# A change to a kernel

A Trainium2 kernel in raw Bass. Each change is traced through the code before it is run; then its result is given, and at the end why.

## The inputs

The reference program's inputs, by name, type and shape:

~~~text
L0_attn_a_x: float32 [32, 256, 128]
L0_attn_a_Wq: float32 [128, 128]
L0_attn_a_Wk: float32 [128, 128]
L0_attn_a_Wq2: float32 [128, 128]
L0_attn_a_Wk2: float32 [128, 128]
L0_attn_a_Wv: float32 [128, 128]
L0_attn_a_Wproj: float32 [128, 128]
L0_attn_b_W_charge: float32 [1, 128]
L0_attn_b_b_charge: float32 [1]
L0_attn_b_W_shell: float32 [64, 128]
L0_attn_b_b_shell: float32 [64]
L0_attn_b_omega: float32 [32, 64]
L0_attn_b_rff_bias: float32 [32]
L0_attn_b_W_combine: float32 [64, 320]
L0_attn_b_W_v: float32 [128, 128]
L0_attn_b_b_v: float32 [128]
L0_attn_b_W_out: float32 [128, 128]
L0_attn_b_b_out: float32 [128]
L0_attn_b_log_temp: float32 []
L0_ffn_centroids: float32 [8, 128]
L0_ffn_ln_g: float32 [128]
L0_ffn_ln_b: float32 [128]
L0_ffn_w1: float32 [8, 128, 512]
L0_ffn_b1: float32 [8, 512]
L0_ffn_w2: float32 [8, 512, 128]
L0_ffn_b2: float32 [8, 128]
~~~

## The kernel

This version passes the check below. Parts that the changes do not touch are left out, as marked.

~~~python
import math
from contextlib import ExitStack
import concourse.bass as bass
from concourse import mybir
F32 = mybir.dt.float32
BF16 = mybir.dt.bfloat16
I32 = mybir.dt.int32
U32 = mybir.dt.uint32
U16 = mybir.dt.uint16
ALU = mybir.AluOpType
ACT = mybir.ActivationFunctionType
AX = mybir.AxisListType
P = 128
D = 128
B, T = 32, 256
TOKENS = B * T
# ... lines 17 to 20 left out
E = 8
CAP = TOKENS // E
F = 512
FC = F // P
SLOTS = CAP // P
# ... lines 26 to 32 left out
CANDS = 15
# ... lines 34 to 40 left out
def wait_apart(eng, semaphore, value, passed):
    eng.wait_ge(semaphore, value)
    eng.sem_inc(passed, 1)
# ... lines 44 to 58 left out
def build(nc, d):
    with ExitStack() as whole:
        def keep(name, shape, dt=F32):
            return whole.enter_context(nc.sbuf_tensor(name, shape, dt))
        k = {
# ... lines 64 to 68 left out
            "high_key": keep("high_key", [P, E, TILES], U16),
            "low_key": keep("low_key", [P, E, TILES], U16),
# ... lines 71 to 77 left out
            "place": keep("place", [P, 2 * SLOTS, TILES], BF16),
            "eighth": keep("eighth", [P, 2 * SLOTS, TILES], BF16),
# ... lines 80 to 98 left out
        k["scores"] = keep("scores", [P, E, TILES])
        norm_rows = nc.dram_tensor("norm_rows", (TOKENS, WIDTH), F32, kind="Internal").ap()
        ffn_rows = nc.dram_tensor("ffn_rows", (TOKENS, D), F32, kind="Internal").ap()
        b2_parts = nc.dram_tensor("b2_parts", (3, E * D), BF16, kind="Internal").ap()
        phase(nc, attention_a, d, k)
        phase(nc, normalise_for_experts, d, k, norm_rows, 0)
        phase(nc, experts, d, k, norm_rows, ffn_rows, b2_parts, 0)
        phase(nc, attention_b, d, k, ffn_rows)
# ... lines 107 to 110 left out
def load_constants(sp, d, k, cent_cleared):
# ... lines 112 to 114 left out
    sp.dma_start(k["cent"][:, 0:E], d["centroids_t"]).then_inc(k["norm_consts"], 16)
    for name in ("digits", "weight", "before", "lanes", "place", "eighth"):
        sp.dma_start(k[name][:], d["c_" + name]).then_inc(k["consts"], 16)
    def wide(name, n):
        return d[name].rearrange("(a b) -> a b", a=1).broadcast_to([P, n])
    w_all, b_all = k["w_all"], k["b_all"]
    for dst, src in ((w_all[:, 0:SHELL], d["w_shell_t"]), (w_all[:, SHELL:SHELL + 1], d["w_charge_t"]),
# ... lines 122 to 126 left out
                     (k["temp"][:], d["L0_attn_b_log_temp"].broadcast_to([P, 1])), (k["decay"][:], d["c_decay"]),
# ... lines 128 to 130 left out
def attention_a(nc, sem, d, k):
# ... lines 132 to 135 left out
    GROUPS = [(0, 1, 0), (1, 1, 0), (0, 1, 1), (1, 1, 1), (0, 0, 0), (0, 0, 1)]
    LAG = 3
    DIAGONAL = [n for n, (keys, queries, half) in enumerate(GROUPS) if keys == queries]
# ... lines 139 to 143 left out
    with ExitStack() as ctx:
# ... lines 145 to 222 left out
        def at(n, count=1):
            return slice(n, n + count) if isinstance(n, int) else bass.ds(n, count)
        def later(g):
            return not isinstance(g, int) or g > 0
        with nc.Block() as block:
# ... lines 228 to 236 left out
            def _(pool):
# ... lines 238 to 246 left out
                def mask(g, n):
                    for b in range(2):
                        pool.wait_ge(patt_done, 2 * (STEPS * g + n) + b + 1)
                        pool.tensor_tensor(patt[n % LAG][:, b, :, :], patt[n % LAG][:, b, :, :], causal[:, None, :].broadcast_to([P, 4, P]),
# ... lines 251 to 356 left out
            def _(dve):
# ... lines 358 to 388 left out
                def rotate(g, t):
# ... lines 390 to 393 left out
                    dve.tensor_tensor(straight[:, t, :, :], src, rope[:, t, 0, None, :].broadcast_to([P, 4 * H, DH]),
                                      ALU.mult).then_inc(terms_done, 1)
                    for a in range(2):
                        here, there = slice(a * DH // 2, (a + 1) * DH // 2), slice((1 - a) * DH // 2, (2 - a) * DH // 2)
                        dve.tensor_tensor(crossed[:, t, :, there], src[:, :, here], rope[:, t, 1, None, here].broadcast_to([P, 4 * H, DH // 2]),
# ... lines 399 to 441 left out
            def _(pe):
                pe.wait_ge(ident_loaded, 16)
                pe.wait_ge(qk_loaded, 16 * 5)
                def turn_xn(g):
# ... lines 446 to 450 left out
                    for t in range(PER):
                        mm = pe.transpose(p_misc[:, t * P:(t + 1) * P], xn[:, t, :], k["ident"][:])
                    mm.then_inc(xt_done, 1)
                def projection(g, t):
# ... lines 455 to 459 left out
                    for c in range(4):
                        mm = pe.matmul(p_turn[32 * c:32 * c + 32, :], xn_t[:, t * P + 32 * c:t * P + 32 * c + 32],
                                       w_qk[:].rearrange("p s q n e -> p (s q n e)"), start=True, stop=True)
                    mm.then_inc(proj_done, 1)
                def values(g):
# ... lines 465 to 467 left out
                    for t in range(PER):
                        for c in range(4):
                            mm = pe.matmul(p_misc[32 * c:32 * c + 32, T + t * P:T + (t + 1) * P],
                                           xn_t[:, t * P + 32 * c:t * P + 32 * c + 32], w_v[:], start=True, stop=True)
                    mm.then_inc(v_done, 1)
                def turn_side(g, side):
# ... lines 474 to 476 left out
                    for half in range(HALVES):
                        for t in range(PER):
                            at_col = (half * PER + t) * P
                            mm = pe.transpose(p_turn[:, at_col:at_col + P], roped[:, t, side, half, :], k["ident"][:])
                    mm.then_inc(turned, 1)
                def scores(g, par, n):
                    keys, queries, half = GROUPS[n]
# ... lines 484 to 489 left out
                    for kind in range(KINDS):
                        for b in range(2):
# ... lines 492 to 495 left out
                            pe.matmul(out[:], k_t[par][rows, half, keys * P:(keys + 1) * P],
                                      q_t[par][rows, half, :, queries * P:(queries + 1) * P],
                                      start=True, stop=True).then_inc(second_done if kind else first_done, 1)
                def z(g, par, n):
                    keys, queries, half = GROUPS[n]
# ... lines 501 to 508 left out
                    for b in range(2):
                        for c in range(4):
                            h = 4 * (2 * half + b) + c
                            begins = n in (0, 4) and b == 0
                            ends = n in (3, 5) and b == 1
                            mm = pe.matmul(p_z[32 * c:32 * c + 32, queries * P:(queries + 1) * P], v[par][:, keys, 32 * h:32 * h + 32],
                                           patt[n % LAG][:, b, c, :], start=begins, stop=ends)
                    mm.then_inc(z_done, 1)
                def output(g):
                    pe.wait_ge(z_copied, g + 1)
                    pe.wait_ge(v_copied, PER * min(g + 3, B) if isinstance(g, int) else PER * g + 3 * PER)
                    for t in range(PER):
                        for c in range(4):
                            mm = pe.matmul(p_misc[32 * c:32 * c + 32, t * P:(t + 1) * P], z_t[:, t * P + 32 * c:t * P + 32 * c + 32],
                                           w_proj[:], start=True, stop=True)
                    mm.then_inc(y_done, 1)
# ... lines 525 to 565 left out
def normalise_for_experts(nc, sem, d, k, norm_rows, layer):
    tag = f"n{layer}"
    steps = TILES // GROUP
    NB = 4
    with ExitStack() as ctx:
# ... lines 571 to 618 left out
        def at(n, count=1):
            return slice(n, n + count) if isinstance(n, int) else bass.ds(n, count)
        with nc.Block() as block:
# ... lines 622 to 654 left out
            def _(dve):
# ... lines 656 to 682 left out
                def place(g, par):
                    dve.wait_ge(scores_turned, g + 3)
                    dve.tensor_scalar(scores[:, :, at(GROUP * g, GROUP)], p_sct[par][:, 0:P].rearrange("p (j e) -> p e j", j=GROUP)[:, 0:E, :],
# ... lines 686 to 701 left out
            def _(pe):
                pe.wait_ge(k["norm_consts"], 16 * 3)
                def turn_rows(g, b):
                    pe.wait_ge(norm_done, GROUP * g + GROUP)
                    pe.wait_ge(copied, g + 1)
                    for j in range(GROUP):
                        mm = pe.transpose(p_t[b % 2][:, j * P:(j + 1) * P], norm[b % NB][:, j, 0:D], k["ident"][:])
                    mm.then_inc(turned, 1)
# ... lines 710 to 715 left out
                def turn(g, b, i):
# ... lines 717 to 720 left out
                    for j in range(GROUP):
                        mm = pe.matmul(p_sc[b % 2][32 * j:32 * j + 32, 0:P], k["cent"][:], norm_t[b % 2][:, j, :], start=True, stop=True)
                    mm.then_inc(scored, 1)
# ... lines 724 to 751 left out
def experts(nc, sem, d, k, norm_rows, ffn_rows, b2_parts, layer):
    tag = f"e{layer}"
    per = TILES // CHUNKS
    SPAN = TILES // 8
# ... lines 756 to 758 left out
    with ExitStack() as ctx:
# ... lines 760 to 763 left out
        digits, weight, before = k["digits"], k["weight"], k["before"]
        lanes, place, eighth, consts = k["lanes"], k["place"], k["eighth"], k["consts"]
        ones = sb("ones", [P, P], BF16)
# ... lines 767 to 779 left out
        high_limit = sb("high_limit", [P, 1])
        low_limit = sb("low_limit", [P, 1])
        higher = sb("higher", [P, TILES], BF16)
        level = sb("level", [P, TILES], BF16)
        above = sb("above", [P, TILES], BF16)
        equal = sb("equal", [P, TILES], BF16)
        sure = sb("sure", [P, 1])
        rank = sb("rank", [P, TILES])
        within = sb("within", [P, TILES])
        chosen = [sb(f"chosen{i}", [P, TILES], BF16) for i in range(2)]
        order = sb("order", [P, TILES])
        slot = sb("slot", [P, TILES])
        rounded = sb("rounded", [P, TILES])
        low_b = sb("low_b", [P, TILES], BF16)
        high_b = sb("high_b", [P, TILES], BF16)
        lane_of = sb("lane_of", [P, CHUNKS, LOW, per], BF16)
        sixteenth = sb("sixteenth", [P, HIGH, TILES], BF16)
        tile_is = sb("tile_is", [P, HIGH, TILES], BF16)
        tile_of = sb("tile_of", [P, 2, HIGH, TILES], BF16)
        quarters = sb("quarters", [P, LOW])
        fold = sb("fold", [P, 2, 2, SLOTS])
        tok_hi = sb("tok_hi", [P, SLOTS])
        flip = sb("flip", [P, E - 1, TILES], I32)
        key = sb("key", [P, E - 1, TILES], I32)
        index = [sb(f"index{i}", [P, SLOTS], U32) for i in range(4)]
        w1 = [sb(f"w1_{i}", [P, F]) for i in range(2)]
        w2 = [sb(f"w2_{i}", [P, FC, D]) for i in range(2)]
        b1 = [sb(f"b1_{i}", [P, FC]) for i in range(2)]
        b2_raw = sb("b2_raw", [P, E])
        b2_split = sb("b2_split", [P, 3, E], BF16)
        b2_left = [sb(f"b2_left{i}", [P, E]) for i in range(2)]
        b2_rows = sb("b2_rows", [3, E, D], BF16)
        rows = [sb(f"rows{i}", [P, SLOTS, WIDTH]) for i in range(2)]
        rows_t = sb("rows_t", [P, CAP])
        hid = sb("hid", [P, FC, CAP])
        yb = [sb(f"yb{i}", [P, SLOTS, D]) for i in range(2)]
        p_cnt = ps("p_cnt")
        p_rank = ps("p_rank")
        p_list = ps("p_list")
        p_t = ps("p_t")
        p_h = [ps(f"p_h{i}") for i in range(2)]
        p_y = [ps(f"p_y{i}") for i in range(2)]
        p_part = p_list[:, 2 * TILES:2 * TILES + LOW]
        p_idx = p_list[:, 2 * TILES + LOW:2 * TILES + LOW + 2 * SLOTS]
        added_back = sem(f"rows_back_{tag}")
        b2_loaded = sem(f"b2_loaded_{tag}")
        b2_step = sem(f"b2_step_{tag}")
        b2_stored = sem(f"b2_stored_{tag}")
        b2_back = sem(f"b2_back_{tag}")
        wl = [sem(f"expert_loaded{i}_{tag}") for i in range(2)]
        reached = sem(f"reached_{tag}")
        counted = sem(f"counted_{tag}")
        sv = sem(f"search_step_{tag}")
        lv = sem(f"list_step_{tag}")
        marked = sem(f"marked_{tag}")
        ranked = sem(f"ranked_{tag}")
        chosen_done = sem(f"chosen_{tag}")
        chosen_ranked = sem(f"chosen_ranked_{tag}")
        lanes_done = sem(f"lanes_done_{tag}")
        tiles_done = sem(f"tiles_done_{tag}")
        parts_done = sem(f"parts_done_{tag}")
        parts_copied = sem(f"parts_copied_{tag}")
        listed = sem(f"listed_{tag}")
        index_done = sem(f"index_done_{tag}")
        gathered = [[sem(f"gathered_{h}_{i}_{tag}") for i in range(2)] for h in range(2)]
        rt_done = sem(f"rows_turned_{tag}")
        rt_copied = sem(f"rows_t_copied_{tag}")
        up_done = sem(f"up_done_{tag}")
        gelu_done = sem(f"gelu_done_{tag}")
        down_done = sem(f"down_done_{tag}")
        y_copied = sem(f"y_copied_{tag}")
        scattered = [sem(f"scattered{i}_{tag}") for i in range(2)]
        wait_passed = sem(f"passed_{tag}")
        keyed = sem(f"keyed_{tag}")
        set_late = sem(f"set_late_{tag}")
        def plan(eng, turn):
            for e in range(E + 2):
                turn(e, e % 2, e // 2)
        def does(e):
            if not isinstance(e, int):
                return True, (e - 1,), True
            lists = () if e == 0 or e > E - 1 else (e - 1,) if e < E - 1 else (e - 1, e)
            return e < E - 1, lists, e >= 2
        def list_of(l, par):
            return index[l % 4]
# ... lines 865 to 870 left out
        with nc.Block() as block:
            @block.sync
            def _(sp):
                def turn(e, par, half):
                    if isinstance(e, int) and e >= E:
                        return
                    at = bass.ds(e, 1) if not isinstance(e, int) else slice(e, e + 1)
                    w1_src = d["L0_ffn_w1"][at, :, :].rearrange("a p f -> (a p) f")
                    w2_src = d["L0_ffn_w2"][at, :, :].rearrange("a (p c) n -> (a p) c n", c=FC)
                    b1_src = d["L0_ffn_b1"][at, :].rearrange("a (p c) -> (a p) c", c=FC)
                    if not isinstance(e, int) or e > 1:
                        sp.wait_ge(y_copied, 2 * e - 2)
                    sp.dma_start(w1[par][:], w1_src).then_inc(wl[par], 16)
                    sp.dma_start(w2[par][:], w2_src).then_inc(wl[par], 16)
                    sp.dma_start(b1[par][:], b1_src).then_inc(wl[par], 16)
                if layer == 0:
                    sp.dma_start(b2_raw[:], d["L0_ffn_b2"].rearrange("e (a j) -> (e a) j", j=E)).then_inc(b2_loaded, 16)
                    sp.wait_ge(b2_step, SPLITS)
                    for part in range(3):
                        sp.dma_start(b2_parts[part, :].rearrange("(a j) -> a j", j=E), b2_split[:, part, :]).then_inc(b2_stored, 16)
                    sp.wait_ge(b2_stored, 16 * 3)
                sp.dma_start(b2_rows[:], b2_parts.rearrange("a (e n) -> a e n", n=D)).then_inc(b2_back, 16)
                plan(sp, turn)
            @block.vector
            def _(dve):
                dve.wait_ge(consts, 16 * 6)
                dve.memset(ones[:], 1.0).then_inc(sv, 1)
                dve.memset(avail[:], 1.0).then_inc(sv, 1)
                dve.tensor_copy(first_cand[:], digits[:, HALF, :, None].broadcast_to([P, CANDS, WIDE])).then_inc(sv, 1)
                dve.memset(count[:, 0:1], float(CAP)).then_inc(sv, 1)
                dve.memset(worth[:, 0, 0:1], 0.0).then_inc(sv, 1)
                dve.tensor_copy(worth[:, :, 1:], weight[:, HALF:PASSES, None].broadcast_to([P, HALF, CANDS])).then_inc(sv, 1)
                late_link = Chain(dve, set_late)
                key_link = Chain(dve, keyed)
                others = k["scores"][:, 1:E, :].bitcast(I32)
                def fold_half(half):
                    dve.tensor_reduce(fold[:, half, :, :], k["ident"][:].rearrange("p (c k h s) -> p h k s c", c=4, k=2, h=2)[:, half, :, :, :],
                                      AX.X, ALU.add).then_inc(set_late, 1)
                def sets_late():
                    return [[lambda: late_link(dve.tensor_copy(table[:], digits[:, HALF:PASSES, :, None].broadcast_to([P, HALF, CANDS, WIDE])))],
# ... lines 911 to 915 left out
                            [lambda: key_link(dve.tensor_copy(k["high_key"][:, 1:E, :], flip[:])),
                             lambda: late_link(dve.tensor_scalar(sixteenth[:, 0:SLOTS, :], eighth[:, 0:SLOTS, :], float(LOW), None, ALU.mult))],
                            [lambda: key_link(dve.tensor_scalar(flip[:], key[:], 0xffff, None, ALU.bitwise_and)),
                             lambda: late_link(dve.tensor_scalar(sixteenth[:, SLOTS:HIGH, :], eighth[:, 0:SLOTS, :], float(LOW), float(LOW * SLOTS),
                                                                 ALU.mult, ALU.add))],
                            [lambda: key_link(dve.tensor_copy(k["low_key"][:, 1:E, :], flip[:]))],
                            [lambda: fold_half(0), lambda: fold_half(1)]]
                dve.wait_ge(sv, SETUP)
                def listing(l, par):
# ... lines 925 to 937 left out
                    def tiles_are():
                        link(dve.tensor_tensor(tile_is[:], high_b[:, None, :].broadcast_to([P, HIGH, TILES]), sixteenth[:],
                                               ALU.is_equal))
                    def tiles():
                        if not isinstance(l, int) or l > 0:
                            dve.wait_ge(listed, l)
                        for kind in range(2):
                            dve.tensor_tensor(tile_of[:, kind, :, :], tile_is[:], place[:, kind * SLOTS, None, :].broadcast_to([P, HIGH, TILES]),
                                              ALU.mult).then_inc(tiles_done, 1)
                    def lane_chunk(c):
                        if c == 0 and (not isinstance(l, int) or l > 0):
                            dve.wait_ge(listed, l)
                        for n in (2 * c, 2 * c + 1):
                            dve.tensor_tensor(lane_of[:, n, :, :], low_b[:, None, n * per:(n + 1) * per].broadcast_to([P, LOW, per]),
                                              lanes[:, 0:LOW, :], ALU.is_equal).then_inc(lanes_done, 1)
                    def copy_parts():
                        dve.wait_ge(parts_done, l + 1)
                        dve.tensor_copy(quarters[:], p_part).then_inc(parts_copied, 1)
                    def result():
                        dve.wait_ge(listed, l + 1)
                        if l >= 4:
                            dve.wait_ge(scattered[l % 2], 16 * SLOTS * (l // 2 - 1))
                        dve.tensor_scalar(tok_hi[:], p_idx[:, 0:SLOTS], float(P), None, ALU.mult).then_inc(index_done, 1)
                        dve.wait_ge(index_done, 2 * l + 1)
                        dve.tensor_tensor(list_of(l, par)[:], tok_hi[:], p_idx[:, SLOTS:2 * SLOTS], ALU.add).then_inc(index_done, 1)
                        assert done[0] == LIST_LINKS, done
                    return slots, parts, tiles_are, tiles, lane_chunk, copy_parts, result
                def turn(e, par, half):
                    seek, lists, _ = does(e)
                    done = [0]
                    def link(ins):
                        done[0] += 1
                        ins.then_inc(sv, 1)
                        dve.wait_ge(sv, SETUP + SEARCH_LINKS * e + done[0])
                    def note(ins):
                        done[0] += 1
                        ins.then_inc(sv, 1)
                    def add_back(c, h):
                        dve.wait_ge(down_done, 2 * c + h + 1)
# ... lines 977 to 986 stand in the diff
                        dve.tensor_scalar(chosen[par][:], avail[:], 0.0, None, ALU.is_gt).then_inc(chosen_done, 1)
                        for l in lists:
                            if l != lists[0]:
                                add_back(e - 3, 1)
                            slots, parts, tiles_are, tiles, lane_chunk, copy_parts, result = listing(l, l % 2)
                            slots(), parts()
                            if l == lists[0]:
                                add_back(e - 3, 0)
                            tiles_are(), tiles()
                            for c in range(CHUNKS // 2):
                                lane_chunk(c)
                            copy_parts(), result()
                        return
                    windows = [[] for _ in range(PASSES)] if e else sets_late()
                    if lists:
                        slots, parts, tiles_are, tiles, lane_chunk, copy_parts, result = listing(lists[0], 1 - par)
                        chunks = [lambda c=c: lane_chunk(c) for c in range(CHUNKS // 2)]
                        windows = [[slots, parts], [tiles_are, chunks[0]], [tiles], chunks[1:3], [chunks[3]], [copy_parts], [result], []]
                    if e >= 3:
                        windows[0].insert(0, lambda: add_back(e - 3, 0))
                        windows[2].append(lambda: add_back(e - 3, 1))
                    low_key = k["low_key"][:, at, :].rearrange("p a n -> p (a n)")
                    link(dve.tensor_tensor(high_of[:], k["high_key"][:, at, :].rearrange("p a n -> p (a n)"), avail[:], ALU.mult))
                    for n in range(PASSES):
                        j, low = n % HALF, n >= HALF
                        c = (cand if j else first_cand)[:, :, None, :].broadcast_to([P, CANDS, TILES // 2 // WIDE, WIDE])
                        keys = low_of if low else high_of
                        for part in range(2):
                            mine = keys[:, part * TILES // 2:(part + 1) * TILES // 2].rearrange("p (a n w) -> p a n w", a=1, w=WIDE)
                            dve.tensor_tensor(reach[:, part, :, :].rearrange("p c (n w) -> p c n w", w=WIDE),
                                              mine.broadcast_to([P, CANDS, TILES // 2 // WIDE, WIDE]), c, ALU.is_ge).then_inc(reached, 1)
                        if n == HALF:
                            note(dve.tensor_scalar(level[:], high_of[:], high_limit[:, 0:1], None, ALU.is_equal))
                        for piece in windows[n]:
                            piece()
                        dve.wait_ge(counted, PASSES * e + n + 1)
                        link(dve.tensor_reduce(count[:, 1:], p_cnt[:, 0:SPAN * CANDS].rearrange("p (c n) -> p c n", c=CANDS), AX.X, ALU.add))
                        reached_to = worth[:, j + 1, 0:1] if j + 1 < HALF else (low_limit if low else high_limit)[:]
# ... lines 1025 to 1030 left out
                            link(dve.scalar_tensor_tensor(level_key[:], high_of[:], high_limit[:, 0:1], low_key, ALU.is_equal, ALU.mult))
                            link(dve.scalar_tensor_tensor(low_of[:], higher[:], 65535.0, level_key[:], ALU.mult, ALU.add))
                    dve.scalar_tensor_tensor(equal[:], low_key, low_limit[:, 0:1], level[:], ALU.is_equal, ALU.mult).then_inc(marked, 1)
                    link(dve.scalar_tensor_tensor(above[:], low_of[:], low_limit[:, 0:1], higher[:], ALU.is_gt, ALU.max,
                                                  accum_out=sure[:]))
                    assert done[0] == MARK_LINKS, done
                    dve.wait_ge(ranked, e + 1)
                    link(dve.tensor_tensor_scan(rank[:], ones_f[:, 0:TILES], p_rank[:, 0:TILES], 0.0, ALU.mult, ALU.add))
                    link(dve.scalar_tensor_tensor(within[:], rank[:], float(CAP), equal[:], ALU.is_lt, ALU.mult))
                    dve.tensor_tensor(chosen[par][:], within[:], above[:], ALU.add).then_inc(chosen_done, 1)
                    dve.wait_ge(chosen_done, e + 1)
                    link(dve.tensor_tensor(avail[:], avail[:], chosen[par][:], ALU.subtract))
                    assert done[0] == SEARCH_LINKS, done
                plan(dve, turn)
            @block.tensor
            def _(pe):
                pe.wait_ge(consts, 16 * 6)
                pe.wait_ge(sv, SETUP)
                def turn(e, par, half):
                    seek, lists, compute = does(e)
                    c = e - 2
                    rest = compute and (not isinstance(e, int) or c > 0)
                    def turn_rows(h):
                        if h == 0:
                            pe.wait_ge(wl[par], 48 * half)
                        pe.wait_ge(gathered[h][par], 16 * SLOTS // 2 * half)
                        if not isinstance(e, int) or c > 0 or h > 0:
                            pe.wait_ge(rt_copied, 2 * c + h)
                        for j in range(4):
                            mm = pe.transpose(p_t[:, j * P:(j + 1) * P], rows[par][:, 4 * h + j, 0:D], k["ident"][:])
                        mm.then_inc(rt_done, 1)
                    def up(m):
                        f, h = m % FC, m // FC
                        pe.wait_ge(rt_copied, 2 * c + h + 1)
                        if m >= 2:
                            pe.wait_ge(gelu_done, 8 * c + m - 1)
                        pe.matmul(p_h[m % 2][:], w1[par][:, f:F:FC], rows_t[:, h * 512:(h + 1) * 512],
                                  start=True, stop=True).then_inc(up_done, 1)
                    def down(t, c=c, par=par):
# ... lines 1070 to 1083 stand in the diff
                        if n == 0:
                            pe.wait_ge(tiles_done, 2 * l + 2)
                        for j in range(2 * per):
                            t = 2 * n * per + j
                            c = j % 4
                            mm = pe.matmul(p_part[32 * c:32 * c + 32, :], tile_of[:, :, :, t].rearrange("p k h -> p (k h)"),
                                           lane_of[:, t // per, :, t % per], start=(t < 4), stop=(t >= TILES - 4))
                        if n == CHUNKS // 2 - 1:
                            mm.then_inc(parts_done, 1)
                    def list_fold(l):
                        pe.wait_ge(parts_copied, l + 1)
                        for half in range(2):
                            mm = pe.matmul(p_idx[64 * half:64 * half + 64, :], quarters[:], fold[:, half, :, :].rearrange("p k s -> p (k s)"),
                                           start=True, stop=True)
                        mm.then_inc(listed, 1)
                    def rank_chosen(l, lpar):
                        pe.wait_ge(chosen_done, l + 1)
                        if not isinstance(l, int) or l > 0:
                            pe.wait_ge(index_done, 2 * l)
                        pe.matmul(p_list[:, 0:TILES], ones[:], chosen[lpar][:], start=True, stop=False)
                        pe.matmul(p_list[:, 0:TILES], before[:], chosen[lpar][:], start=False, stop=False)
                        pe.matmul(p_list[:, 1:TILES], minus_before[:], chosen[lpar][:, 0:TILES - 1], start=False, stop=True).then_inc(chosen_ranked, 1)
                    pieces = [[] for _ in range(PASSES + 2)]
                    turned = [lambda h=h: turn_rows(h) for h in range(2)] if compute else []
                    ups = [lambda m=m: up(m) for m in range(8)] if compute else []
                    downs = [lambda t=t: down(t) for t in range(SLOTS)] if compute else []
                    late = [lambda t=t: down(t, c - 1, 1 - par) for t in range(5, SLOTS)] if rest else []
                    if compute:
                        pieces = [turned[0:1] + late, ups[0:2] + turned[1:2] + ups[2:3], ups[3:6], ups[6:7], ups[7:8], downs[0:1],
                                  downs[1:2], downs[2:3], downs[3:4], downs[4:5]]
                    if isinstance(e, int) and e >= E:
                        pieces[0] = late[0:1] + turned[0:1] + late[1:2] + turned[1:2] + late[2:3]
                        pieces[1] = ups[0:3]
                    if isinstance(e, int) and e == E + 1:
                        pieces.append(downs[5:8])
                    if not seek:
                        for n, piece in enumerate(sum(pieces, [])):
# ... lines 1121 to 1134 stand in the diff
                    if lists:
                        l = lists[0]
                        for n, chunks in ((3, (0, 1, 2)), (4, (3,))):
                            pieces[n] = pieces[n] + [lambda q=q: list_chunk(l, q) for q in chunks]
                        pieces[5] = [lambda: list_fold(l)] + pieces[5]
                    for n in range(PASSES):
                        for q in range(TILES // SPAN):
                            if q % 4 == 0:
                                pe.wait_ge(reached, 2 * PASSES * e + 2 * n + q // 4 + 1)
                            mm = pe.matmul(p_cnt[:, 0:SPAN * CANDS], ones[:],
                                           reach[:, q // 4, :, (q % 4) * SPAN:(q % 4 + 1) * SPAN],
                                           start=(q == 0), stop=(q == TILES // SPAN - 1))
                        mm.then_inc(counted, 1)
                        if not compute:
                            for _ in range(3):
                                pe.matmul(p_h[0][:], ones[:], lanes[:, 0:LOW, :].rearrange("p a n -> p (a n)"), start=True, stop=True)
                        for piece in pieces[n]:
                            piece()
                    if e == 0:
                        pe.wait_ge(set_late, LATE)
                    pe.wait_ge(marked, e + 1)
                    pe.matmul(p_rank[:, 0:TILES], ones[:], equal[:], start=True, stop=False)
                    pe.matmul(p_rank[:, 0:TILES], before[:], equal[:], start=False, stop=False)
                    pe.matmul(p_rank[:, 1:TILES], minus_before[:], equal[:, 0:TILES - 1], start=False, stop=False)
                    pe.wait_ge(sv, SETUP + SEARCH_LINKS * e + MARK_LINKS)
                    pe.matmul(p_rank[:, 0:1], ones_f[:], sure[:, 0:1], start=False, stop=True).then_inc(ranked, 1)
                    for piece in pieces[PASSES]:
                        piece()
                    rank_chosen(e, par)
                    for piece in pieces[PASSES + 1]:
                        piece()
                plan(pe, turn)
            @block.scalar
            def _(act):
                act.wait_ge(k["norm_consts"], 16 * 3)
                def turn(e, par, half):
                    _, _, compute = does(e)
                    if not compute:
# ... lines 1173 to 1181 left out
                    def gelu(m):
                        f, h = m % FC, m // FC
                        act.wait_ge(up_done, 8 * c + m + 1)
                        if later:
                            act.wait_ge(down_done, 2 * c)
                        act.wait_ge(wl[par], 48 * half)
                        act.activation(hid[:, f, h * 512:(h + 1) * 512], p_h[m % 2][:], ACT.Gelu_apprx_tanh,
                                       bias=b1[par][:, f:f + 1]).then_inc(gelu_done, 1)
                    def bring_back():
                        if c >= 2:
                            act.wait_ge(scattered[par], 16 * SLOTS * (c // 2))
                        for j in range(SLOTS):
                            act.activation(yb[par][:, j, :], rows[par][:, j, 0:D], ACT.Identity, bias=rows[par][:, j, D + 1:D + 2],
                                           scale=rows[par][:, j, D:D + 1]).then_inc(added_back, 1)
# ... lines 1196 to 1198 left out
                    copy_rows(1)
                    for m in range(2, 8):
                        gelu(m)
                    bring_back()
                plan(act, turn)
            @block.gpsimd
            def _(pool):
                pool.wait_ge(consts, 16 * 6)
                if layer == 0:
                    link = Chain(pool, b2_step)
                    pool.wait_ge(b2_loaded, 16)
                    link(pool.tensor_copy(b2_split[:, 0, :], b2_raw[:]))
                    link(pool.tensor_tensor(b2_left[0][:], b2_raw[:], b2_split[:, 0, :], ALU.subtract))
                    link(pool.tensor_copy(b2_split[:, 1, :], b2_left[0][:]))
                    link(pool.tensor_tensor(b2_left[1][:], b2_left[0][:], b2_split[:, 1, :], ALU.subtract))
                    link(pool.tensor_copy(b2_split[:, 2, :], b2_left[1][:]))
                def gather(l, lpar):
                    if not isinstance(l, int) or l > 1:
                        pool.wait_ge(rt_done, 2 * l - 2)
                        pool.wait_ge(added_back, SLOTS * (l - 1))
                    wait_apart(pool, index_done, 2 * l + 2, wait_passed)
                    for j in range(SLOTS):
                        pool.indirect_dma_start(rows[lpar][:, j, :], None, norm_rows,
                                                bass.IndirectOffsetOnAxis(ap=list_of(l, lpar)[:, j:j + 1], axis=0)).then_inc(gathered[j // 4][lpar], 16)
                def scatter(c, par, half, h):
                    part = slice(h * SLOTS // 2, (h + 1) * SLOTS // 2)
                    wait_apart(pool, y_copied, 2 * c + h + 1, wait_passed)
                    for j in range(part.start, part.stop):
                        pool.indirect_dma_start(ffn_rows, bass.IndirectOffsetOnAxis(ap=list_of(c, par)[:, j:j + 1], axis=0),
                                                yb[par][:, j, :], None).then_inc(scattered[par], 16)
                def turn(e, par, half):
                    _, lists, compute = does(e)
                    last = len(lists) > 1
                    if compute and (not isinstance(e, int) or e > 2):
                        for h in range(2):
                            scatter(e - 3, 1 - par, half, h)
                            if last:
                                gather(lists[h], lists[h] % 2)
# ... lines 1237 to 1244 stand in the diff
def attention_b(nc, sem, d, k, rows_dram):
    W = FEAT + D
    TURN = 2 * PI
    KC = 3
    steps = TILES // GROUP
    LOADS = (0, 4, 8) + tuple(range(16, TILES + 1, 8))
    EDGES = (0, 4, 8, 16, 32, 48, TILES)
    SHARES = len(EDGES) - 1
    EARLY = steps // 2
    PARTS = ((0, TILES // 2), (TILES // 2, 3 * TILES // 4), (3 * TILES // 4, TILES))
    HEAD = 3
    def share(tile):
        return next(q for q in range(SHARES) if tile < EDGES[q + 1])
    with ExitStack() as ctx:
        def sb(name, shape, dt=F32):
            return ctx.enter_context(nc.sbuf_tensor(f"{name}_ab", shape, dt))
        def ps(name):
            return ctx.enter_context(nc.psum_tensor(f"{name}_ab", [P, 512], F32))
        w_all, w_shell, omega_t, b_shell = k["w_all"], k["w_shell"], k["omega_t"], k["b_shell"]
        b_all, b_rff, temp, c_mag, decay = k["b_all"], k["b_rff"], k["temp"], k["c_mag"], k["decay"]
        w_comb, w_out, b_out, bar, ident_b = k["w_comb"], k["w_out"], k["b_out"], k["bar"], k["ident_b"]
        values = sb("values", [P, TILES, D])
        phases = sb("phases", [P, TILES, 2, RFF])
        powers = sb("powers", [P, TILES, NM])
        eps = sb("eps", [P, 1])
        warm = sb("warm", [P, 1])
        sums = sb("sums", [P, TILES, 2])
        gap = sb("gap", [P, TILES])
        gap2 = sb("gap2", [P, TILES])
        var = sb("var", [P, TILES])
        std = sb("std", [P, TILES])
        small = [sb(f"small{i}", [P, 1]) for i in range(6)]
        bv_wide = sb("bv_wide", [P, P])
        a = [sb(f"a{i}", [P, GROUP, D]) for i in range(2)]
        a_t = [sb(f"a_t{i}", [P, GROUP, P]) for i in range(2)]
        feat = sb("feat", [P, TILES, FEAT])
        sq = [sb(f"sq{i}", [P, GROUP, SHELL]) for i in range(2)]
        ss = sb("ss", [P, TILES])
# ... lines 1283 to 1301 left out
        p_o, p_y, p_pt, p_phi = ps("p_o"), ps("p_y"), ps("p_pt"), ps("p_phi")
        p_t, p_f, p_w = p_tp, [p_s, [p_o, p_y]], p_pt
# ... lines 1304 to 1370 left out
        def at(n, count=1):
            return slice(n, n + count) if isinstance(n, int) else bass.ds(n, count)
        with nc.Block() as block:
# ... lines 1374 to 1386 left out
            def _(pool):
# ... lines 1388 to 1400 left out
                def products(g, par):
                    pool.wait_ge(tpt_done, PER * (g + 1))
                    for t in range(PER):
                        tile = at(PER * g + t)
                        pool.tensor_tensor(tp[par][:, t, 0:NM * 2 * RFF].rearrange("p (m f) -> p m f", m=NM),
                                           phases[:, tile, :, :].rearrange("p a b c -> p a (b c)").broadcast_to([P, NM, 2 * RFF]),
                                           powers[:, tile, :].rearrange("p a m -> p m a").broadcast_to([P, NM, 2 * RFF]),
                                           ALU.mult).then_inc(tp_done, 1)
                def values_and_bias(g, par):
                    pool.wait_ge(o_done, g + 1)
                    pool.tensor_copy(v[par][:], values[:, at(PER * g, PER), :]).then_inc(v_done, 1)
                    pool.tensor_tensor(k["x"][:, at(PER * g, PER), :], k["x"][:, at(PER * g, PER), :],
                                       b_out[:, None, :].broadcast_to([P, PER, D]), ALU.add).then_inc(xb_done, 1)
# ... lines 1414 to 1431 left out
            def _(pe):
# ... lines 1433 to 1438 left out
                def turn_rows(g):
# ... lines 1440 to 1442 left out
                    for j in range(GROUP):
                        mm = pe.transpose(p_t[g % 2][:, j * P:(j + 1) * P], a[g % 2][:, j, :], k["ident"][:])
                    mm.then_inc(turned, 1)
                turn_rows(0)
                for g in range(steps):
# ... lines 1448 to 1452 left out
                    for j in range(GROUP):
                        mm = pe.matmul(p_f[g % 2][j // 2][:, (j % 2) * 256:(j % 2) * 256 + W], a_t[g % 2][:, j, :], w_all[:],
                                       start=True, stop=True)
                        if j % 2:
                            mm.then_inc(made, 1)
                def turn_products(g, par):
                    for t in range(PER):
                        pe.wait_ge(tp_done, PER * g + t + 1)
                        pe.wait_ge(tpt_copied, ROOM + PER * g)
                        for c in range(KC):
                            mm = pe.transpose(p_tp[t][:, c * P:(c + 1) * P], tp[par][:, t, c * P:(c + 1) * P], k["ident"][:])
                        mm.then_inc(tpt_done, 1)
                def combine(g, par):
                    pe.wait_ge(tpt_copied, ROOM + PER * g + PER)
                    pe.wait_ge(phi_copied, ROOM + g)
                    for c in range(KC):
                        mm = pe.matmul(p_phi[:, 0:T], w_comb[:, c, :], tp_t[par][:, c, :], start=(c == 0), stop=(c == KC - 1))
                    mm.then_inc(phi_done, 1)
# ... lines 1471 to 1478 left out
                def turn_probs(g, par):
                    pe.wait_ge(e_done, 2 * g + 2)
                    pe.wait_ge(pt_copied, ROOM + g)
                    for c in range(3):
                        mm = pe.transpose(p_pt[:, c * P:(c + 1) * P], prob[par][:, c * P:(c + 1) * P], k["ident"][:])
                    mm.then_inc(pt_done, 1)
# ... lines 1485 to 1490 left out
                def output(g, par):
                    pe.wait_ge(o_copied, ROOM + g + 1)
                    pe.wait_ge(x_done, 2 * PER + 2 * g)
                    for t in range(PER):
                        mm = pe.matmul(p_y[:, t * D:(t + 1) * D], o_t[par][:, t * P:(t + 1) * P], w_out[:], start=True, stop=True)
                    mm.then_inc(y_done, 1)
# ... lines 1497 to 1516 left out
            def _(act):
# ... lines 1518 to 1535 left out
                def keep_values(g):
                    for half in range(2):
                        act.wait_ge(feat_done, 2 * g + half + 1)
                        part = slice(GROUP * g + 2 * half, GROUP * g + 2 * half + 2)
                        act.activation(values[:, part, :], p_f[g % 2][half][:, :].rearrange("p (t w) -> p t w", t=2)[:, :, FEAT:W],
# ... lines 1541 to 1623 left out
            def _(dve):
# ... lines 1625 to 1627 left out
                dve.tensor_copy(bv_wide[:], k["b_v"][:].broadcast_to([P, P])).then_inc(widened, 1)
# ... lines 1629 to 1666 left out
                def keep_features(g):
                    for half in range(2):
                        dve.wait_ge(made, 2 * g + half + 1)
                        part = slice(GROUP * g + 2 * half, GROUP * g + 2 * half + 2)
                        dve.tensor_tensor(feat[:, part, :], p_f[g % 2][half][:, :].rearrange("p (t w) -> p t w", t=2)[:, :, 0:FEAT],
                                          b_all[:, None, :].broadcast_to([P, 2, FEAT]), ALU.add).then_inc(feat_done, 1)
# ... lines 1673 to 1682 left out
                def angle_steps(n):
# ... lines 1684 to 1686 left out
                    def scaled():
                        dve.tensor_tensor(proj[:, part, :], feat[:, part, SHELL + 1:FEAT],
                                          ss[:, part, None].broadcast_to([P, size, RFF]), ALU.mult).then_inc(step, 1)
                    def offset():
                        dve.wait_ge(step, 1)
                        dve.tensor_tensor(proj[:, part, :], proj[:, part, :], b_rff[:, None, :].broadcast_to([P, size, RFF]),
# ... lines 1693 to 1704 left out
                def raise_charges(side):
# ... lines 1706 to 1712 left out
                    dve.tensor_tensor(powers[:, part, :], powers[:, part, :], c_mag[:, None, :].broadcast_to([P, TILES // 2, NM]),
# ... lines 1714 to 1755 left out
                def add(g, par):
# ... lines 1757 to 1761 left out
                    for t in range(PER):
                        xs = k["x"][:, at(PER * g + t), :].rearrange("p a e -> p (a e)")
                        dve.scalar_tensor_tensor(xs, p_y[:, t * D:(t + 1) * D], rmass[par][:, t:t + 1], xs,
# ... lines 1765 to 1799 left out
def _constants():
# ... lines 1801 to 1817 left out
    c["c_lanes"] = np.broadcast_to(p[None, :, None], (P, P, 8)).astype(bfloat16)
    place = np.zeros((P, 2, SLOTS, TILES), np.float32)
    place[:, 0] = np.arange(TILES)
    place[:, 1] = p[:, None, None]
    c["c_place"] = place.reshape(P, 2 * SLOTS, TILES).astype(bfloat16)
    c["c_eighth"] = np.broadcast_to(np.tile(np.arange(SLOTS), 2)[None, :, None], (P, 2 * SLOTS, TILES)).astype(bfloat16)
# ... lines 1824 to 1849 left out
~~~

## The check

Each version is built for the chip and then run in the instruction-level simulator with its race detector on. The run must end, and the outputs must be finite and agree with the reference within bounds. A version can fail by a data race, a semaphore race, a deadlock, NaN or inf, wrong values, a read of memory that it has not written, or a refusal by the build. The simulator fills memory that was never written with NaN and refuses most reads of bytes that still belong to an earlier tile.

## Change 1, to the kernel above

~~~diff
--- before.py
+++ after.py
@@ -977,10 +977,18 @@
                         dve.wait_ge(added_back, SLOTS * c + 4 * h + 4)
                         half_rows = yb[c % 2][:, 4 * h:4 * h + 4, :]
                         dve.tensor_tensor(half_rows, half_rows, p_y[h][:, :].rearrange("p (t n) -> p t n", n=D), ALU.add).then_inc(y_copied, 1)
+                    def add_back_pair(c, q):
+                        dve.wait_ge(down_done, 2 * c + q + 1)
+                        dve.wait_ge(added_back, SLOTS * c + 2 * q + 2)
+                        pair_rows = yb[c % 2][:, 2 * q:2 * q + 2, :]
+                        pair_y = p_y[q // 2][:, (q % 2) * 2 * D:(q % 2 + 1) * 2 * D]
+                        dve.tensor_tensor(pair_rows, pair_rows, pair_y.rearrange("p (t n) -> p t n", n=D), ALU.add).then_inc(y_copied, 1)
                     if isinstance(e, int) and e >= E:
-                        for c in (e - 3, e - 2) if e == E + 1 else (e - 3,):
-                            add_back(c, 0)
-                            add_back(c, 1)
+                        add_back(e - 3, 0)
+                        add_back(e - 3, 1)
+                        if e == E + 1:
+                            for q in range(4):
+                                add_back_pair(e - 2, q)
                         return
                     at = bass.ds(e, 1) if not isinstance(e, int) else slice(e, e + 1)
                     if not seek:
@@ -1070,14 +1078,16 @@
                         pe.wait_ge(gelu_done, 8 * c + (4 if t < 4 else 8))
                         if t % 4 == 0 and (not isinstance(c, int) or c > 0):
                             pe.wait_ge(y_copied, 2 * c - 1 + t // 4)
-                        if t % 4 == 0:
+                        group = 2 if c == E - 1 else 4
+                        if t % group == 0:
                             if c == 0 and t == 0:
                                 pe.wait_ge(b2_back, 16)
-                            pe.matmul(p_y[t // 4][:, :], ones[0:3, :], b2_rows[:, c, None, :].broadcast_to([3, 4, D]), start=True, stop=False)
+                            pe.matmul(p_y[t // 4][:, (t % 4) * D:(t % 4 + group) * D], ones[0:3, :],
+                                      b2_rows[:, c, None, :].broadcast_to([3, group, D]), start=True, stop=False)
                         for f in range(FC):
                             mm = pe.matmul(p_y[t // 4][:, (t % 4) * D:(t % 4 + 1) * D], hid[:, f, t * P:(t + 1) * P], w2[par][:, f, :],
-                                           start=False, stop=(t % 4 == 3 and f == FC - 1))
-                        if t % 4 == 3:
+                                           start=False, stop=(t % group == group - 1 and f == FC - 1))
+                        if t % group == group - 1:
                             mm.then_inc(down_done, 1)
                     def list_chunk(l, n):
                         pe.wait_ge(lanes_done, CHUNKS * l + 2 * n + 2)
@@ -1121,14 +1131,14 @@
                             if lists and n == 6:
                                 for q in range(CHUNKS // 2):
                                     list_chunk(E - 2, q)
-                            if lists and n == 7:
+                            if lists and n == 8:
                                 list_fold(E - 2)
-                            if lists and n == 8:
+                            if lists and n == 9:
                                 rank_chosen(E - 1, (E - 1) % 2)
-                            if lists and n == 13:
+                            if lists and n == 15:
                                 for q in range(CHUNKS // 2):
                                     list_chunk(E - 1, q)
-                            if lists and n == 15:
+                            if lists and n == 17:
                                 list_fold(E - 1)
                             piece()
                         return
@@ -1237,8 +1247,11 @@
                     if lists and not last:
                         gather(lists[0], 1 - par)
                     if isinstance(e, int) and e == E + 1:
-                        for h in range(2):
-                            scatter(e - 2, par, half, h)
+                        for q in range(4):
+                            wait_apart(pool, y_copied, 2 * (e - 2) + q + 1, wait_passed)
+                            for j in (2 * q, 2 * q + 1):
+                                pool.indirect_dma_start(ffn_rows, bass.IndirectOffsetOnAxis(ap=list_of(e - 2, par)[:, j:j + 1], axis=0),
+                                                        yb[par][:, j, :], None).then_inc(scattered[par], 16)
                 plan(pool, turn)
                 for par in range(2):
                     pool.wait_ge(scattered[par], 16 * SLOTS * (E // 2))
~~~

### Trace

1. Hunks in order.
- DVE `turn`: new `add_back_pair(c, q)`, with waits on `down_done` and `added_back`, reading half a bank of `p_y[q // 2]`, updating two rows of `yb[c % 2]`, and incrementing `y_copied`. At e = E + 1 = 9 it runs four times for expert 7. Expert 6 keeps `add_back`.
- PE `down`: `group = 2 if c == E - 1 else 4`. For c = 7 the bias matmul covers two tiles (256 columns), and `down_done` is incremented every two tiles.
- PE, non-search turn: `list_fold(E - 2)` moves to n = 8, `rank_chosen(E - 1)` to 9, the chunks of list 7 to 15, `list_fold(E - 1)` to 17.
- Pool: at e = 9 the last scatter is split into four pairs, each waiting on `y_copied`.

2. Semaphore counts. Experts 0 to 6 raise `down_done` by two each, to 14. Expert 7 raises it at t = 1, 3, 5, 7, giving 15 to 18. `dve.wait_ge(down_done, 2 * c + q + 1)` asks for 15, 16, 17, 18. `y_copied` is 14 after expert 6, then 15 to 18, and Pool waits `2 * (e - 2) + q + 1` = 15 to 18. For `added_back`, ACT increments once per tile, and `SLOTS * c + 2 * q + 2` asks 58, 60, 62, 64, which are exactly the tiles of each pair. No count is out of reach.

3. Final scatter total. For par 1 the tail waits 16 * 8 * 4 = 512. Experts 1, 3, 5 give 128 each, and expert 7 gives four pairs of 2 * 16 = 32, that is 128. The total is 512. The index columns j = 2q, 2q + 1 match the rows that `add_back_pair` wrote.

4. Does the renumbering strand a call? At e = 7, c = 5, lists = (6, 7). The flat order is turned0 and three late downs (n = 0 to 3), ups0, ups1, turned1, ups2 (4 to 7), ups3 to 5 (8 to 10), ups6 (11), ups7 (12), downs0 to 4 (13 to 17). The highest n is 17, so `if lists and n == 17` is reached.

5. Do the moved calls form a cycle? Chunks of list 6 at n = 6 need lanes from DVE, which come after `add_back(4, 0)`. That needs `down_done` 9, raised in turn 6. Fold 6 at n = 8 waits `parts_copied` 7, which follows those chunks. Rank at n = 9 waits `index_done` 14, which DVE reaches from `listed` 7 at n = 8. List 7's DVE work opens with `add_back(4, 1)`, needing `down_done` 10 from the late downs at n = 1 to 3. downs0 at n = 13 asks `y_copied` 9 and downs4 asks 10, both from DVE work already enabled. Fold 7 at n = 17 follows chunks at n = 15. No cycle appears in the printed waits.

6. Shapes of the new operands. The bias output is `p_y[..][:, (t % 4) * D:(t % 4 + 2) * D]`, 256 columns for `b2_rows[:, c, None, :].broadcast_to([3, 2, D])`, 3 partitions on both input sides. `pair_y` is [P, 256] viewed as [P, 2, 128], against `yb[1][:, 2q:2q + 2, :]`. One PSUM input and one SBUF input are legal on VectorE.

7. Accumulation bits. The second pair's bias matmul (t = 2) has `start=True` in the bank that holds pair 0. By the Trainium skill's page on PSUM, that clears the `has_written` bits of the whole 2 KiB bank, not the data. Pair 0's last accumulating matmul (t = 1, f = 3) was issued earlier, and matmuls complete in program order, so no later matmul accumulates into columns 0:256. The values of pair 0 survive.

8. Is the read of pair 0 ordered with the writes of pair 1? Both pairs q = 0 and q = 1 lie in `p_y[0]`: columns 0:256 and 256:512 of one 2 KiB bank, on all 128 partitions. DVE's read starts once `down_done` is 15, incremented by the matmul t = 1, f = 3. What does PE wait for before t = 2? The printed waits in `down` that apply for c = 7 are `pe.wait_ge(gelu_done, 8 * c + (4 if t < 4 else 8))`, that is 60, already met at t = 0, and the `y_copied` wait guarded by `if t % 4 == 0`, skipped at t = 2. The lines at the head of `down` between its `def` and the hunk are not visible except for these; the y_copied wait that protects the bank remains tied to t % 4.

9. Could the turn's order supply it? At e = 9 `lists` is empty, so the flat loop only runs `piece()`: ups7, downs0, downs1, downs2 and so on. Nothing between downs1 and downs2 waits on `y_copied` 15. In the other direction DVE waits for 15, not 16, so its read need not come after t = 3. The two are unordered both ways.

10. Would they actually overlap? ups7 precedes downs0 and waits for `gelu_done` 62. ACT then does gelu(7) and two `bring_back` activations before `added_back` reaches 58. In that time PE has begun t = 0 to 3, eighteen matmuls in all with two biases, so the read of columns 0:256 can fall within t = 2 or t = 3. The exact moment is not needed: no semaphore separates them.

11. Does disjointness of columns excuse it? The Trainium skill's page on PSUM says a TensorE write and a VectorE read on one bank and 32-partition quadrant collide even at disjoint columns, that the hardware does not arbitrate, and that guarding must go by bank rather than address. Here all four quadrants are shared. The old form raised `down_done` only at t % 4 == 3, after which PE moved to the other bank.

12. Remaining places. The same conflict recurs in `p_y[1]` for q = 2 against t = 6 and 7. Between the banks, t = 4 waits `y_copied` 14, the copy-out of expert 6's second half, so the reuse of `p_y[1]` is covered. ACT's later `bring_back` rows of `yb[1]` are disjoint from the pair that DVE updates.

13. Weighing: counts, totals, shapes and list order hold. The fault is the unordered use of one bank: PE writing pair 1 while DVE reads pair 0, present on every schedule as a missing order. Numerically the data would survive, so the forecast is a reported PSUM bank race rather than wrong values.

Verdict before the run: it fails with a data race (chance of passing: 7 in 100).

### Result

The version failed with a data race.

~~~text
PsumBankConflict: PSUM bank conflict (core 0): DVE READ(p_y0_e0) and the earlier PE WRITE(p_y0_e0) both use PSUM bank 6, partitions 0-31, and nothing orders them: the earlier instruction is PE instruction #4996 and engine DVE is only synchronized with PE instructions through #4987.
Prior Instruction I-6160 :  PE Matmult out=[dt.float32@p_y0_e0_set+384:[[512, 128], [1, 128]]] in=[dt.float32@w2_1_e0_set+384:[[512, 128], [1, 128]], dt.float32@hid_e0_set+3456:[[4096, 128], [1, 128]]] start_tensor_calc=False stop_tensor_calc=True tile_size=(128, 128) tile_position=(0, 0)  update:S[down_done_e0]++1
Current Instruction I-4272 : DVE TensorTensor wait:S[rows_back_e0]>=58 out=[dt.float32@yb1_e0_set:[[1024, 128], [1, 256]]] in=[dt.float32@yb1_e0_set:[[1024, 128], [1, 256]], dt.float32@p_y0_e0_set:[[512, 128], [1, 256]]] op=AluOpType.add  update:S[y_copied_e0]++1
~~~

## Trying a fix

Step 8 found it. PE #4987 is the t = 1 matmul that raises `down_done` to 15; the nine after it, one bias and eight products, end at #4996, which writes `p_y0` at +384, tile 3. DVE's read of columns 0:256 shares bank 6.

~~~diff
--- before.py
+++ after.py
@@ -820,4 +820,5 @@
         p_h = [ps(f"p_h{i}") for i in range(2)]
         p_y = [ps(f"p_y{i}") for i in range(2)]
+        p_pair = [p_y[0], p_cnt, p_y[1], p_rank]
         p_part = p_list[:, 2 * TILES:2 * TILES + LOW]
         p_idx = p_list[:, 2 * TILES + LOW:2 * TILES + LOW + 2 * SLOTS]
@@ -982,5 +983,5 @@
                         dve.wait_ge(added_back, SLOTS * c + 2 * q + 2)
                         pair_rows = yb[c % 2][:, 2 * q:2 * q + 2, :]
-                        pair_y = p_y[q // 2][:, (q % 2) * 2 * D:(q % 2 + 1) * 2 * D]
+                        pair_y = p_pair[q][:, (q % 2) * 2 * D:(q % 2 + 1) * 2 * D]
                         dve.tensor_tensor(pair_rows, pair_rows, pair_y.rearrange("p (t n) -> p t n", n=D), ALU.add).then_inc(y_copied, 1)
                     if isinstance(e, int) and e >= E:
@@ -1080,11 +1081,12 @@
                             pe.wait_ge(y_copied, 2 * c - 1 + t // 4)
                         group = 2 if c == E - 1 else 4
+                        bank = p_pair[t // 2] if group == 2 else p_y[t // 4]
                         if t % group == 0:
                             if c == 0 and t == 0:
                                 pe.wait_ge(b2_back, 16)
-                            pe.matmul(p_y[t // 4][:, (t % 4) * D:(t % 4 + group) * D], ones[0:3, :],
+                            pe.matmul(bank[:, (t % 4) * D:(t % 4 + group) * D], ones[0:3, :],
                                       b2_rows[:, c, None, :].broadcast_to([3, group, D]), start=True, stop=False)
                         for f in range(FC):
-                            mm = pe.matmul(p_y[t // 4][:, (t % 4) * D:(t % 4 + 1) * D], hid[:, f, t * P:(t + 1) * P], w2[par][:, f, :],
+                            mm = pe.matmul(bank[:, (t % 4) * D:(t % 4 + 1) * D], hid[:, f, t * P:(t + 1) * P], w2[par][:, f, :],
                                            start=False, stop=(t % group == group - 1 and f == FC - 1))
                         if t % group == group - 1:
~~~

Each pair of expert 7 gets its own bank, so PE writes elsewhere while DVE reads, for `p_y[1]` too. `p_cnt` and `p_rank` are last read in turn 6, before `chosen_done` 7, which PE awaits in `rank_chosen`. No count changes and no PSUM is added. The left-out `ps` likely makes every tensor 512 columns wide, as its calls carry only names. The remaining risk is a fault in the moved list calls or a left-out user of those banks. Chance of passing: 92 in 100.

The patched version passed the check.

The pass confirms that the pair reads no longer conflict with PE's writes in the simulator; the patched version was not run on a chip. The patch cures the fault in both banks and adds no wait, so the four-pair split stays. It gives up `p_cnt` and `p_rank` as spare banks in the last turn. That `ps` gives them full width rested on left-out lines; the pass bears it out. The moved list calls were not tested alone.

## Why change 1 failed

The deciding rule is in the message and in the Trainium skill's PSUM page: TensorE writes and VectorE reads must be ordered by bank and quadrant, even at disjoint columns. In the original kernel `down_done` rose only at `t % 4 == 3`, after PE's last write to the bank, and PE's next use of it waited for `y_copied`.

Overlap on a chip raises `PSUM_COLLISION` and mostly gives the reader wrong data, so the result on a chip can be wrong (not run).

The trace in hindsight. Steps 8, 9 and 11 decided it: same bank, no wait at t = 2, and disjoint columns no excuse.

Step 8 is false in "The lines at the head of `down` between its `def` and the hunk are not visible": the hunk begins directly after the `def`, with the `gelu_done` wait, so every wait of `down` is printed.

Step 10 is incomplete in "ACT then does gelu(7)": `gelu_done` 62 covers only m = 0 to 5 of expert 7, so ACT may still have gelu(6) to finish before gelu(7) and `bring_back`. That only gives PE more time, and the verdict does not rest on it.

Step 13 is false for a chip in "Numerically the data would survive": by the skill page colliding readers mostly get wrong data.

Step 12's second conflict, q = 2 against t = 6 and 7 in `p_y[1]`, follows from the same lines but is not named by the message; the patched version lacks it, since `p_pair[3]` is `p_rank`. The pass supports the renumbered list calls of steps 4 and 5 in the simulator.

To carry over. When a completion signal is moved to the middle of a PSUM bank's writes so that a reader can start earlier, check whether the writer goes on in the same bank and quadrants without waiting for that reader; disjoint columns do not separate them.
